# A change to a kernel

A Trainium2 kernel in Tile. Each change is traced through the code before it is run; then its result is given, and at the end why.

## The inputs

The reference program's inputs, by name, type and shape:

~~~text
x: float32 [8, 96, 64, 64]
L0_conv_in_proj_w: float32 [384, 96]
L0_conv_conv_w: float32 [192, 1, 4]
L0_conv_conv_b: float32 [192]
L0_conv_x_proj_w: float32 [38, 192]
L0_conv_dt_proj_w: float32 [192, 6]
L0_conv_dt_proj_b: float32 [192]
L0_conv_A_log: float32 [192, 16]
L0_conv_D: float32 [192]
L0_conv_out_proj_w: float32 [96, 192]
L0_conv_ln_gamma: float32 [96]
L0_conv_ln_beta: float32 [96]
L1_attn_Wqkv: float32 [96, 288]
L1_attn_bqkv: float32 [288]
L1_attn_Wff: float32 [96, 96]
L1_attn_bff: float32 [96]
L1_ffn_W1: float32 [384, 96]
L1_ffn_b1: float32 [384]
L1_ffn_W2: float32 [96, 384]
L1_ffn_b2: float32 [96]
~~~

## The kernel

This version passes the check below. Lines that stand in the diff are not repeated here, as marked.

~~~python
from contextlib import ExitStack
import concourse.bass as bass
import concourse.tile as tile
from concourse import mybir
from concourse.masks import make_identity
from concourse._compat import with_exitstack
F32 = mybir.dt.float32
F32R = mybir.dt.float32r
F16 = mybir.dt.float16
F8 = mybir.dt.float8e5
AF = mybir.ActivationFunctionType
ALU = mybir.AluOpType
C = 96
NS = 16
NJ = 3
NG = 4
NU = NJ * NG * 2
T = 512
# ... lines 19 to 50 stand in the diff
    ctx: ExitStack,
    tc: tile.TileContext,
    x: bass.AP,
    in_proj_w: bass.AP,
    conv_w: bass.AP,
    conv_b: bass.AP,
    x_proj_w: bass.AP,
    dt_proj_w: bass.AP,
    dt_proj_b: bass.AP,
    A_log: bass.AP,
    D: bass.AP,
    out_proj_w: bass.AP,
    ln_gamma: bass.AP,
    ln_beta: bass.AP,
    Wqkv: bass.AP,
    bqkv: bass.AP,
    Wff: bass.AP,
    bff: bass.AP,
    W1: bass.AP,
    b1: bass.AP,
    W2: bass.AP,
    b2: bass.AP,
    out: bass.AP,
):
    nc = tc.nc
    B, _, L = x.shape
    NP = B // 2
    NCH = L // T
    PSUM = bass.MemoryType.PSUM
    const = ctx.enter_context(tc.tile_pool(name="const", bufs=1))
    p1 = ctx.enter_context(tc.tile_pool(name="p1", bufs=1))
# ... lines 82 to 93 stand in the diff
        nc.gpsimd.affine_select(
            out=t, in_=t, pattern=[[-size, n], [0, size]], compare_op=ALU.is_ge,
            fill=0.0, base=0, channel_multiplier=1,
        )
        nc.gpsimd.affine_select(
            out=t, in_=t, pattern=[[size, n], [0, size]], compare_op=ALU.is_ge,
            fill=0.0, base=size - 1, channel_multiplier=-1,
        )
        return t.rearrange("p n s -> p (n s)")
    groups = blocks("groups", 3, 32, 1.0)
    heads = blocks("heads", 16, 6, 0.25)
# ... lines 105 to 111 stand in the diff
                nc.gpsimd.affine_select(
                    out=sn[rows], in_=sn[rows], pattern=[[-1, NG], [0, 32]],
                    compare_op=ALU.is_equal, fill=0.0, base=-(16 * b + 4 * g),
                    channel_multiplier=1,
                )
            nc.vector.tensor_copy(sel[64:128, g, b], sn[64:128].rearrange("p n e -> p (n e)"))
    ssum = const.tile([128, 32], F32, name="ssum")
    for n in range(NG):
        rows = slice(32 * n, 32 * n + 32)
        nc.vector.tensor_copy(ssum[rows], ident[rows, rows])
    gamma = const.tile([128, C], F32, name="gamma")
    nc.sync.dma_start(gamma, ln_gamma.unsqueeze(0).to_broadcast([128, C]))
    idb = const.tile([C + 1, C], F32, name="idb")
    nc.vector.tensor_copy(idb[0:C], ident[0:C, 0:C])
    nc.sync.dma_start(idb[C : C + 1], ln_beta.unsqueeze(0))
    xr = const.tile([C + 1, 2, T], F32, name="xr")
    nc.vector.memset(xr[C : C + 1], 1.0)
    cb = const.tile([128, NJ], F32, name="cb")
    dtb = const.tile([128, NJ], F32, name="dtb")
    dvec = const.tile([128, NJ], F32, name="dvec")
    aneg = const.tile([128, 2 * NJ, NG], F32, name="aneg")
    b1q = const.tile([128, 3], F32, name="b1q")
    b2q = const.tile([C, 1], F32, name="b2q")
    cw = const.tile([C, 2, 4], F32, name="cw")
    with nc.allow_non_contiguous_dma(reason="small per-channel vectors"):
        for h in range(2):
            rows = slice(64 * h, 64 * h + 64)
            nc.scalar.dma_start(cb[rows], conv_b.rearrange("(j p) -> p j", p=64))
# ... lines 140 to 150 stand in the diff
    nc.scalar.activation(aneg, aneg, AF.Exp)
    nc.vector.tensor_scalar_mul(aneg, aneg, -1.0)
    wk = const.tile([C, 4, 2 * C], F32, name="wk")
    wz = const.tile([C, 2 * C], F32, name="wz")
    xpT = const.tile([128, NJ, C], F32, name="xpT")
    dtT = const.tile([2 * RANK, NJ, 128], F32, name="dtT")
    woT = const.tile([128, NJ, C], F32, name="woT")
    dd = const.tile([128, NJ, 128], F32, name="dd")
    wqkv = const.tile([C + 1, 3 * C], F32, name="wqkv")
    wqT = const.tile([C, C + 1], F32, name="wqT")
    wff = const.tile([C, C], F32, name="wff")
    bffr = const.tile([C + 1, C], F32, name="bffr")
    w1T = const.tile([C, HID], F8, name="w1T")
    w2T = const.tile([128, 3, C], F8, name="w2T")
    nc.sync.dma_start(wqkv[0:C], Wqkv)
    nc.sync.dma_start(wqkv[C : C + 1], bqkv.unsqueeze(0))
# ... lines 167 to 179 stand in the diff
    ps = psum()
    for g in range(2):
        nc.tensor.transpose(ps[0:C, g * C : (g + 1) * C], wn[:, 2 + g, :], ident[0:C, 0:C])
    nc.vector.tensor_copy(wz, ps[0:C, 0 : 2 * C])
    xn = passing([C, NJ, 128], "xn")
    nc.vector.memset(xn, 0.0)
    dn = passing([128, NJ, 2 * RANK], "dn")
    nc.vector.memset(dn, 0.0)
    xsrc = x_proj_w.rearrange("r (j e) -> r j e", e=64)
    with nc.allow_non_contiguous_dma(reason="small weights"):
        for h in range(2):
            cols = slice(64 * h, 64 * h + 64)
            for to, of, n in ((0, 0, RANK), (32, RANK, NS), (64, RANK + NS, NS)):
                nc.sync.dma_start(
                    xn[to + n * h : to + n * h + n, :, cols], xsrc[of : of + n]
                )
            nc.scalar.dma_start(
                dn[cols, :, RANK * h : RANK * h + RANK],
                dt_proj_w.rearrange("(j p) r -> p j r", p=64),
            )
    for j in range(NJ):
        ps = psum()
        nc.tensor.transpose(ps[:, 0:C], xn[:, j, :], ident[0:C, 0:C])
        nc.tensor.transpose(ps[0 : 2 * RANK, C : C + 128], dn[:, j, :], ident)
        nc.vector.tensor_copy(xpT[:, j, :], ps[:, 0:C])
        nc.vector.tensor_copy(dtT[:, j, :], ps[0 : 2 * RANK, C : C + 128])
        nc.vector.tensor_scalar_mul(dd[:, j, :], ident, dvec[:, j : j + 1])
    on = passing([C, NJ, 2, 64], "on")
    for h in range(2):
        nc.sync.dma_start(on[:, :, h, :], out_proj_w.rearrange("c (j e) -> c j e", e=64))
    ps = psum()
    for j in range(NJ):
        nc.tensor.transpose(
            ps[:, j * C : (j + 1) * C], on[:, j].rearrange("p h e -> p (h e)"),
            ident[0:C, 0:C],
        )
    nc.vector.tensor_copy(woT.rearrange("p j c -> p (j c)"), ps[:, 0 : NJ * C])
    ps = psum()
    nc.tensor.transpose(ps[0:C, 0 : C + 1], wqkv[:, 0:C], ident[0 : C + 1, 0 : C + 1])
    nc.vector.tensor_copy(wqT, ps[0:C, 0 : C + 1])
    w1n = passing([128, 3, C], "w1n")
    nc.sync.dma_start(w1n, W1.rearrange("(m p) c -> p m c", p=128))
    ps = psum()
    for m in range(3):
        nc.tensor.transpose(ps[0:C, m * 128 : (m + 1) * 128], w1n[:, m, :], ident)
    nc.vector.tensor_copy(w1T, ps[0:C, 0:HID], saturate=False)
    w2n = passing([C, HID], "w2n")
    nc.sync.dma_start(w2n, W2)
    ps = psum()
    for m in range(3):
        nc.tensor.transpose(
            ps[:, m * C : (m + 1) * C], w2n[:, m * 128 : (m + 1) * 128], ident[0:C, 0:C]
        )
    nc.vector.tensor_copy(
        w2T.rearrange("p m c -> p (m c)"), ps[:, 0 : 3 * C], saturate=False
    )
    b8 = p2.tile([128, 4], F8, tag="qT", name="b8")
    nc.vector.tensor_copy(b8[:, 0:3], b1q, saturate=False)
    nc.vector.tensor_copy(b8[0:C, 3:4], b2q, saturate=False)
    nc.vector.tensor_copy(b1q, b8[:, 0:3])
# ... lines 240 to 250 stand in the diff
        nmr = p2.tile([128, n], F32, tag=f"nm{tag}", name="nm")
        st = p2.tile([128, n, 6], F32, tag=f"st{tag}", name="st")
        for i in range(n):
            nc.vector.bn_stats(st[:, i, :], src[:, i, :])
        for i in range(n):
            nc.vector.bn_aggr(mv[:, i, :], st[:, i, :])
        nc.gpsimd.tensor_scalar_mul(nmr, mv[:, :, 0], -1.0)
        rsqrt(rstd, mv[:, :, 1], 1e-5)
        nc.gpsimd.tensor_mul(nmr, nmr, rstd)
        return rstd, nmr
    def normalise(dst, src, norm, q):
# ... lines 262 to 310 stand in the diff
        h = 3 if c else 0
        if not c:
            nc.vector.memset(t[:, :, 0:3], 0.0)
        nc.sync.dma_start(
            t[:, :, 3 - h : T + 3],
            x[2 * p : 2 * p + 2, :, c * T - h : (c + 1) * T].rearrange("b c t -> c b t"),
        )
        x_next[p, c] = t
    def chain_p(p, c, s, after):
        rstd, nmr = gn[p]
        xt = x_next.pop((p, c))
        u = p1.tile([C, 2, T + 3], F32, tag="u", name="u")
        for b in range(2):
            nc.scalar.activation(
                u[:, b, :], xt[:, b, :], AF.Identity,
                bias=nmr[:, b : b + 1], scale=rstd[:, b : b + 1],
            )
        if c == 0:
            nc.vector.memset(u[:, :, 0:3], 0.0)
# ... lines 330 to 344 stand in the diff
                nc.tensor.matmul(
                    ps[64 * b : 64 * b + 64, :], lhsT=wz[:, 64 * j : 64 * j + 64],
# ... lines 347 to 411 stand in the diff
            for n in range(NG):
                nc.sync.dma_start(
                    t[32 * n : 32 * n + 32],
                    s[of][:, j, :].rearrange("(q e) t -> e q t", e=32),
                )
    def rows_b(s, g):
        t = s["b", g] = p2.tile([128, 2, T], F32, tag="bb", name="bb", bufs=NG)
        for n in range(NG):
            nc.sync.dma_start(
                t[32 * n : 32 * n + 32],
                s["bd"].rearrange("(b n) t -> n b t", b=2)[NG * g + n]
                .unsqueeze(0)
                .to_broadcast([32, 2, T]),
            )
    def where(u):
        return u // (2 * NG), (u // 2) % NG, u % 2
    def products_b(s, u):
        j, g, b = where(u)
        dbu = s["dbu", u] = p2.tile([128, 2, T], F32, tag="dbu", name="dbu", bufs=AHEAD + 1)
        nc.gpsimd.tensor_mul(
            dbu, s["du", j][:, 2 * b : 2 * b + 2, :],
            s["b", g][:, b, :].unsqueeze(1).to_broadcast([128, 2, T]),
# ... lines 434 to 440 stand in the diff
    def decay(s, u, h):
        j, g, b = where(u)
        da = s["da", u, h] = ps_all.tile([128, T], F32, tag="da", name="da", bufs=2)
        nc.scalar.activation(
            da, s["dl", j][:, 2 * b + h, :], AF.Exp, scale=aneg[:, 2 * j + h, g : g + 1]
        )
# ... lines 447 to 457 stand in the diff
                q = 64 * b + 32 * h
                nc.tensor.matmul(
# ... lines 460 to 467 stand in the diff
            return (s, v) if v < NU else (nxt, v - NU)
        if u:
            nc.scalar.copy(state["new"][:, u - 1, :], s.pop(("hs", u - 1))[:, :, T - 1])
        else:
            if prev is not None:
# ... lines 473 to 494 stand in the diff
            nc.vector.tensor_tensor_scan(
                hs[:, h, :], s.pop(("da", u, h)), dbu[:, h, :],
                0.0 if first else state["last"][:, u, h : h + 1], ALU.mult, ALU.add,
            )
# ... lines 499 to 524 stand in the diff
                nc.tensor.matmul(
                    ps[:, k * C : (k + 1) * C], lhsT=xr[:, b, k * 128 : (k + 1) * 128], rhs=idb,
# ... lines 527 to 559 stand in the diff
        norm = norm_stats(x1, 2 * NK, "x")
# ... lines 561 to 571 stand in the diff
                t = t1e[:, b * NK + k, :]
                nc.tensor.matmul(
                    ps[0 : C + 1, 0 : C + 1], lhsT=t, rhs=t, start=(k == 0), stop=(k == NK - 1)
                )
            return ps[0 : C + 1, 0 : C + 1]
        def collect(b, ps):
            if c == 0:
                nc.vector.tensor_copy(gram[p][:, b, :], ps)
            else:
# ... lines 581 to 589 stand in the diff
        kept[p, c] = (x1d, t1d)
# ... lines 591 to 630 stand in the diff
        x2 = p2.tile([128, NK, C], F32, tag=of_x2 or f"x2{b}", name="x2", bufs=bufs)
        tp = p2.tile([128, NK, C + 1], F32, tag=of_t1 or f"tp{b}", name="tp", bufs=bufs)
        nc.sync.dma_start(tp, t1d[:, blk, :])
        nc.sync.dma_start(x2, x1d[:, blk, :])
        yield
        ps = psum(bank)
        for k in range(NK):
            nc.tensor.transpose(ps[0 : C + 1, k * 128 : (k + 1) * 128], tp[:, k, :], ident)
        yield
        tT = p2.tile([C + 1, T], F32, tag="rows", name="tT")
        nc.scalar.copy(tT, ps[0 : C + 1, :])
        yield
        ps = psum(bank)
        for k in range(NK):
            nc.tensor.matmul(
                ps[:, k * C : (k + 1) * C], lhsT=tT[:, k * 128 : (k + 1) * 128],
                rhs=attn_w[p][:, b, :], start=True, stop=True,
            )
        yield
        x2f = x2.rearrange("p k c -> p (k c)")
# ... lines 651 to 656 stand in the diff
        yield
        ps = psum(bank)
        for k in range(NK):
            nc.tensor.transpose(ps[0:C, k * 128 : (k + 1) * 128], o2[:, k, :], ident)
        yield
        qT = p2.tile([C, T], F8, tag="qT", name="qT")
        nc.scalar.activation(qT, ps[0:C, :], AF.Copy, saturate=False)
        yield
        h8 = []
        h16 = []
        def hidden(m):
            ps = psum(bank)
            nc.tensor.matmul(
                ps, lhsT=w1T[:, m * 128 : (m + 1) * 128], rhs=qT, start=True, stop=True
            )
            return ps
        def rounded(m, ps):
            h16.append(p2.tile([128, T], F16, tag="h16", name="h16"))
            nc.scalar.copy(h16[m], ps)
# ... lines 676 to 684 stand in the diff
        rounded(0, ps)
        ps = hidden(1)
        yield
        rounded(1, ps)
        relu(0)
        ps = hidden(2)
        yield
        rounded(2, ps)
        relu(1)
        yield
        relu(2)
        yield
        ps = psum(bank)
        for m in range(3):
            nc.tensor.matmul(
                ps[0:C, :], lhsT=w2T[:, m, :], rhs=h8[0][:, m, :], start=(m == 0), stop=(m == 2)
            )
# ... lines 702 to 708 stand in the diff
        yield
        res = p2.tile([C, T], F32, tag="rows", name="res")
        nc.vector.tensor_add(res, ps[0:C, :], y16)
        nc.sync.dma_start(out[2 * p + b, :, c * T : (c + 1) * T], res)
    chunks = [(p, c) for p in range(NP) for c in range(NCH)]
    slots = [{} for _ in chunks]
# ... lines 715 to 721 stand in the diff
    for g in range(NG):
# ... lines 723 to 753 stand in the diff
            running[name] = gen
        if next(running[name], "end") == "end":
            del running[name]
    def run_out(gens, lag=0):
        waiting, gens, turn = list(gens), [], 0
        while waiting or gens:
            while waiting and turn >= 0:
                gens.append(waiting.pop(0))
                turn -= lag
            gens = [g for g in gens if next(g, "end") != "end"]
            turn += 1
    with tc.manual_schedule():
        for u in range(AHEAD):
            products_b(slots[0], u)
        for h in range(2):
            decay(slots[0], 0, h)
        rows_c(slots[0], 0)
        for i, (p, c) in enumerate(chunks):
            s = slots[i]
            prev = slots[i - 1] if i else None
            nxt = slots[i + 1] if i + 1 < N else None
            def steps(u):
                if u == 0:
                    spread(s, 1)
                if u == 2 * NG:
                    spread(s, 2)
# ... lines 780 to 804 stand in the diff
    "L0_conv_conv_w",
    "L0_conv_conv_b",
    "L0_conv_x_proj_w",
    "L0_conv_dt_proj_w",
    "L0_conv_dt_proj_b",
    "L0_conv_A_log",
    "L0_conv_D",
    "L0_conv_out_proj_w",
    "L0_conv_ln_gamma",
    "L0_conv_ln_beta",
    "L1_attn_Wqkv",
    "L1_attn_bqkv",
    "L1_attn_Wff",
    "L1_attn_bff",
    "L1_ffn_W1",
    "L1_ffn_b1",
    "L1_ffn_W2",
    "L1_ffn_b2",
]
def kernel(**inputs):
    import numpy as _np
    import concourse.bacc as _bacc
    import concourse.tile as _tile
    from concourse import mybir as _mybir
    from concourse.bass_utils import run_bass_kernel_spmd as _run
    nc = _bacc.Bacc("TRN2", target_bir_lowering=False, num_devices=1)
    shape = inputs["x"].shape
    flat = (shape[0], shape[1], shape[2] * shape[3])
    arrays, args = {}, []
    for name in _INS:
        a = _np.ascontiguousarray(inputs[name])
        if name == "x":
            a = a.reshape(flat)
        arrays[f"in_{name}_dram"] = a
        args.append(
            nc.dram_tensor(
                f"in_{name}_dram", a.shape, _mybir.dt.from_np(a.dtype), kind="ExternalInput"
            ).ap()
        )
    args.append(nc.dram_tensor("out_0_dram", flat, _mybir.dt.float32, kind="ExternalOutput").ap())
    with _tile.TileContext(nc) as tc:
        tile_mamba_linear_attention_ffn(tc, *args)
    r = _run(nc, [arrays], core_ids=[0])
    return r.results[0]["out_0_dram"].reshape(shape)
~~~

## The check

Each version is built for the chip and then run in the instruction-level simulator with its race detector on. The run must end, and the outputs must be finite and agree with the reference within bounds. A version can fail by a data race, a semaphore race, a deadlock, NaN or inf, wrong values, a read of memory that it has not written, or a refusal by the build. The simulator fills memory that was never written with NaN and refuses most reads of bytes that still belong to an earlier tile. Tile gives a tile its slot at its first write; tiles of one tag take their slots in the order in which the code first writes them, while other ready work may be reordered; a deadlock over slots is found when the kernel is built.

## Change 1, to the kernel above

~~~diff
--- before.py
+++ after.py
@@ -19,32 +19,33 @@
 NK = T // 128
 HID = 384
 RANK = 6
+ROWS_B = (16, 18, 20, 22)
 AHEAD = 3
 STEPS = {
-    0: "F0 F1 W1 W1",
-    1: "P W1 F0 F1",
-    2: "P F1 F0 E W1 Ga",
-    3: "W1 F0 E P F1",
-    4: "F0 E P F1 Ga Gb",
-    5: "F0 P F1",
-    6: "F0 P F1 W1 Gc",
-    7: "W1 W1 F0 P Gc",
-    8: "W1 F0 E P Gc",
-    9: "F0 P Gc",
-    10: "F0 P W1 Gc",
-    11: "E P W1 W1",
-    12: "E P W1 Gc",
-    13: "E P F1",
-    14: "Ga",
-    15: "E P F1",
-    16: "P F1",
-    17: "P E F1 F0",
-    18: "F1 E",
-    19: "E F0",
-    20: "E F0 F1",
-    21: "F0 F1",
-    22: "F0 F1 W0",
-    23: "F1 W0 W0",
+    0: "F0 F1",
+    1: "P F0 F1",
+    2: "F0 F1 E G0",
+    3: "F1 E P G6",
+    4: "E F1 P",
+    5: "F0 E P",
+    6: "F0 E P",
+    7: "E F0 P",
+    8: "E W0 F0 P",
+    9: "F0 F1 E W0 P G0 G1 G2 G3 G4 G5",
+    10: "P F0 W0",
+    11: "F0 E P W0 G6",
+    12: "W0 E P F0",
+    13: "F0 P W1 G6",
+    14: "E F1 F0 P W1 G6",
+    15: "F1 E F0 P W1 G5 G6",
+    16: "E F1 W1 G6",
+    17: "W1 G6 F1 P",
+    18: "F1 P",
+    19: "E F1 P",
+    20: "E F1 F0",
+    21: "E F1 P",
+    22: "E F1",
+    23: "E F0 F1 P",
 }
 @with_exitstack
 def tile_mamba_linear_attention_ffn(
@@ -82,12 +83,76 @@
     p2 = ctx.enter_context(tc.tile_pool(name="p2", bufs=2))
     dram = ctx.enter_context(tc.tile_pool(name="dram", bufs=2, space=bass.MemoryType.DRAM))
     ps_all = ctx.enter_context(tc.tile_pool(name="ps_all", bufs=1, space=PSUM))
+    def view(t, shape):
+        n = 1
+        for d in shape[1:]:
+            n *= d
+        t = t.rearrange("p a t -> p (a t)")[0 : shape[0], 0:n]
+        if len(shape) == 3:
+            t = t.rearrange("p (a b) -> p a b", a=shape[1])
+        elif len(shape) == 4:
+            t = t.rearrange("p (a b c) -> p a b c", a=shape[1], b=shape[2])
+        return t
     def psum(tag="mp"):
-        return ps_all.tile([128, T], F32, tag=tag, name=tag, bufs=2 if tag == "mp" else 1)
+        return ps_all.tile([128, T], F32, tag=tag, name=tag, bufs=2 if tag == "cc" else 1)
     ident = const.tile([128, 128], F32, name="ident")
     make_identity(nc, ident)
     mhalf = const.tile([128, 8], F32, name="mhalf")
     nc.vector.memset(mhalf, -0.5)
+    def rsqrt(out_, var, eps):
+        nc.gpsimd.tensor_scalar_add(out_, var, eps)
+        nc.gpsimd.tensor_tensor(
+            out_, out_, mhalf[0 : out_.shape[0], 0 : out_.shape[1]], op=ALU.pow
+        )
+    gn = {}
+    def chain_g(p, ahead=1):
+        st = p2.tile([C, 2, NCH, 6], F32, tag="gnst", name="gnst")
+        def load(c):
+            if ahead > 1:
+                t = p2.tile([128, 2, T], F32, tag="dbu", name="xg", bufs=AHEAD + 1)[0:C]
+            else:
+                t = p1.tile([C, 2, T], F32, tag="x1", name="xg")
+            nc.sync.dma_start(
+                t, x[2 * p : 2 * p + 2, :, c * T : (c + 1) * T].rearrange("b c t -> c b t")
+            )
+            return t
+        loaded = [load(c) for c in range(ahead)]
+        yield
+        for c in range(NCH):
+            t = loaded.pop(0)
+            for b in range(2):
+                nc.vector.bn_stats(st[:, b, c, :], t[:, b, :])
+            if c + ahead < NCH:
+                loaded.append(load(c + ahead))
+            yield
+        mv = p2.tile([C, 2, 2], F32, tag="gnmv", name="gnmv")
+        for b in range(2):
+            nc.vector.bn_aggr(mv[:, b, :], st[:, b].rearrange("p c s -> p (c s)"))
+        mean = p2.tile([C, 2], F32, tag="gnmean", name="gnmean")
+        rstd = p2.tile([C, 2], F32, tag="gnrstd", name="gnrstd")
+        dev = p2.tile([C, 2], F32, tag="gndev", name="gndev")
+        m0 = p2.tile([C, 2], F32, tag="gnm0", name="gnm0")
+        nmr = p2.tile([C, 2], F32, tag="gnnmr", name="gnnmr")
+        nc.vector.tensor_copy(m0, mv[:, :, 0])
+        yield
+        ps = psum("mE")
+        nc.tensor.matmul(ps[0:C, 0:2], lhsT=groups, rhs=m0, start=True, stop=True)
+        yield
+        nc.vector.tensor_scalar_mul(mean, ps[0:C, 0:2], 1.0 / 3.0)
+        nc.vector.tensor_sub(dev, m0, mean)
+        nc.vector.tensor_mul(dev, dev, dev)
+        nc.vector.tensor_add(dev, dev, mv[:, :, 1])
+        yield
+        ps = psum("mE")
+        nc.tensor.matmul(ps[0:C, 0:2], lhsT=groups, rhs=dev, start=True, stop=True)
+        yield
+        nc.vector.tensor_scalar_mul(dev, ps[0:C, 0:2], 1.0 / 3.0)
+        rsqrt(rstd, dev, 1e-5)
+        yield
+        nc.vector.scalar_tensor_tensor(nmr, mean, -1.0, rstd, ALU.mult, ALU.mult)
+        gn[p] = (rstd, nmr)
+    first_g = chain_g(0, AHEAD + 1)
+    next(first_g)
     def blocks(name, size, n, value):
         t = const.tile([C, n, size], F32, name=name)
         nc.vector.memset(t, value)
@@ -105,7 +170,7 @@
     sel = const.tile([128, NG, 2, 128], F32R, name="sel")
     for g in range(NG):
         for b in range(2):
-            sn = p2.tile([128, NG, 32], F32, tag="hs", name="sn", bufs=3)
+            sn = view(p2.tile([128, 2, T], F32, tag="hs", name="sn", bufs=2), [128, NG, 32])
             for q in range(2):
                 rows = slice(64 + 32 * q, 96 + 32 * q)
                 nc.vector.memset(sn[rows], 1.0)
@@ -140,11 +205,10 @@
             nc.scalar.dma_start(dtb[rows], dt_proj_b.rearrange("(j p) -> p j", p=64))
             nc.scalar.dma_start(dvec[rows], D.rearrange("(j p) -> p j", p=64))
         for n in range(NG):
-            for i in range(2 * NJ):
-                nc.scalar.dma_start(
-                    aneg[32 * n : 32 * n + 32, i, :],
-                    A_log[32 * i : 32 * i + 32].rearrange("e (g n) -> e g n", n=NG)[:, :, n],
-                )
+            nc.scalar.dma_start(
+                aneg[32 * n : 32 * n + 32],
+                A_log.rearrange("(i e) (g n) -> e i g n", e=32, n=NG)[:, :, :, n],
+            )
         nc.scalar.dma_start(b1q, b1.rearrange("(m p) -> p m", p=128))
         nc.scalar.dma_start(b2q, b2.unsqueeze(1))
         nc.scalar.dma_start(cw, conv_w.rearrange("(g p) o k -> p g (o k)", p=C))
@@ -167,13 +231,14 @@
     nc.sync.dma_start(wff, Wff)
     nc.sync.dma_start(bffr[C : C + 1], bff.unsqueeze(0))
     def passing(shape, name):
-        return p2.tile(shape, F32, tag="pr", name=name, bufs=4)
+        t = p2.tile([128, 2, T], F32, tag="pr", name=name, bufs=4)
+        return view(t, shape)
     wn = passing([C, 4, C], "wn")
     nc.sync.dma_start(wn, in_proj_w.rearrange("(g p) c -> p g c", p=C))
     for k in range(4):
         ps = psum()
         for g in range(2):
-            ws = p2.tile([C, C], F32, tag="hs", name="ws", bufs=3)
+            ws = view(p2.tile([128, 2, T], F32, tag="hs", name="ws", bufs=2), [C, C])
             nc.vector.tensor_scalar_mul(ws, wn[:, g, :], cw[:, g, k : k + 1])
             nc.tensor.transpose(ps[0:C, g * C : (g + 1) * C], ws, ident[0:C, 0:C])
         nc.vector.tensor_copy(wk[:, k, :], ps[0:C, 0 : 2 * C])
@@ -240,11 +305,6 @@
     nc.vector.tensor_copy(b2q, b8[0:C, 3:4])
     t1e = const.tile([128, 2 * NK, C + 1], F32, name="t1e")
     nc.vector.memset(t1e[:, :, C : C + 1], 1.0)
-    def rsqrt(out_, var, eps):
-        nc.gpsimd.tensor_scalar_add(out_, var, eps)
-        nc.gpsimd.tensor_tensor(
-            out_, out_, mhalf[0 : out_.shape[0], 0 : out_.shape[1]], op=ALU.pow
-        )
     def norm_stats(src, n, tag):
         mv = p2.tile([128, n, 2], F32, tag=f"mv{tag}", name="mv")
         rstd = p2.tile([128, n], F32, tag=f"rs{tag}", name="rs")
@@ -262,49 +322,6 @@
         nc.scalar.activation(
             dst, src, AF.Identity, bias=norm[1][:, q : q + 1], scale=norm[0][:, q : q + 1]
         )
-    gn = {}
-    def chain_g(p):
-        st = p2.tile([C, 2, NCH, 6], F32, tag="gnst", name="gnst")
-        def load(c):
-            t = p1.tile([C, 2, T], F32, tag="xg", name="xg")
-            nc.sync.dma_start(
-                t, x[2 * p : 2 * p + 2, :, c * T : (c + 1) * T].rearrange("b c t -> c b t")
-            )
-            return t
-        t = load(0)
-        yield
-        for c in range(NCH):
-            for b in range(2):
-                nc.vector.bn_stats(st[:, b, c, :], t[:, b, :])
-            if c + 1 < NCH:
-                t = load(c + 1)
-            yield
-        mv = p2.tile([C, 2, 2], F32, tag="gnmv", name="gnmv")
-        for b in range(2):
-            nc.vector.bn_aggr(mv[:, b, :], st[:, b].rearrange("p c s -> p (c s)"))
-        mean = p2.tile([C, 2], F32, tag="gnmean", name="gnmean")
-        rstd = p2.tile([C, 2], F32, tag="gnrstd", name="gnrstd")
-        dev = p2.tile([C, 2], F32, tag="gndev", name="gndev")
-        m0 = p2.tile([C, 2], F32, tag="gnm0", name="gnm0")
-        nmr = p2.tile([C, 2], F32, tag="gnnmr", name="gnnmr")
-        nc.vector.tensor_copy(m0, mv[:, :, 0])
-        yield
-        ps = psum("mE")
-        nc.tensor.matmul(ps[0:C, 0:2], lhsT=groups, rhs=m0, start=True, stop=True)
-        yield
-        nc.vector.tensor_scalar_mul(mean, ps[0:C, 0:2], 1.0 / 3.0)
-        nc.vector.tensor_sub(dev, m0, mean)
-        nc.vector.tensor_mul(dev, dev, dev)
-        nc.vector.tensor_add(dev, dev, mv[:, :, 1])
-        yield
-        ps = psum("mE")
-        nc.tensor.matmul(ps[0:C, 0:2], lhsT=groups, rhs=dev, start=True, stop=True)
-        yield
-        nc.vector.tensor_scalar_mul(dev, ps[0:C, 0:2], 1.0 / 3.0)
-        rsqrt(rstd, dev, 1e-5)
-        yield
-        nc.vector.scalar_tensor_tensor(nmr, mean, -1.0, rstd, ALU.mult, ALU.mult)
-        gn[p] = (rstd, nmr)
     x_next = {}
     def load_x(p, c):
         t = p1.tile([C, 2, T + 3], F32, tag="x", name="x")
@@ -330,15 +347,13 @@
         if after:
             load_x(*after)
         yield
-        def conv(j):
-            ps = psum()
-            for k in range(4):
+        def conv(j, ps, part):
+            for k in range(2 * part, 2 * part + 2):
                 for b in range(2):
                     nc.tensor.matmul(
                         ps[64 * b : 64 * b + 64, :], lhsT=wk[:, k, 64 * j : 64 * j + 64],
                         rhs=u[:, b, k : k + T], start=(k == 0), stop=(k == 3),
                     )
-            return ps
         def proj_z(j):
             ps = psum()
             for b in range(2):
@@ -347,65 +362,61 @@
                     rhs=u[:, b, 3 : T + 3], start=True, stop=True,
                 )
             return ps
-        ps = conv(0)
-        yield
-        xz = s["xz"] = p2.tile([128, 2 * NJ, T], F32, tag="xz", name="xz")
+        xm = zs = None
         for j in range(NJ):
-            nxt = conv(j + 1) if j + 1 < NJ else proj_z(0)
-            nc.scalar.activation(xz[:, j, :], ps, AF.Identity, bias=cb[:, j : j + 1])
-            ps = nxt
-            if j + 1 == NJ:
-                ps2 = proj_z(1)
+            if j:
+                nc.scalar.activation(xm[:, j - 1, :], ps, AF.Identity, bias=cb[:, j - 1 : j])
+            ps = psum()
+            conv(j, ps, 0)
             yield
-        nc.scalar.copy(xz[:, 3, :], ps)
-        nc.scalar.copy(xz[:, 4, :], ps2)
-        ps = proj_z(2)
-        yield
-        nc.scalar.copy(xz[:, 5, :], ps)
-        yield
-        nc.scalar.activation(xz, xz, AF.Silu)
+            conv(j, ps, 1)
+            yield
+            if not j:
+                xm = s["xm"] = p2.tile([128, NJ, T], F32, tag="xm", name="xm")
+        nc.scalar.activation(xm[:, NJ - 1, :], ps, AF.Identity, bias=cb[:, NJ - 1 : NJ])
+        zs = s["zs"] = p2.tile([128, NJ, T], F32, tag="zs", name="zs")
+        for j in range(NJ):
+            ps = proj_z(j)
+            yield
+            nc.scalar.copy(zs[:, j, :], ps)
+        yield
+        nc.scalar.activation(xm, xm, AF.Silu)
+        nc.scalar.activation(zs, zs, AF.Silu)
         yield
         dbl = p1.tile([64, T], F32, tag="dbl", name="dbl")
         ps = psum()
         for j in range(NJ):
             nc.tensor.matmul(
-                ps[0:C, :], lhsT=xpT[:, j, :], rhs=xz[:, j, :],
+                ps[0:C, :], lhsT=xpT[:, j, :], rhs=xm[:, j, :],
                 start=(j == 0), stop=(j == NJ - 1),
             )
         yield
         nc.scalar.copy(dbl, ps[0:64, :])
-        cs = s["cs"] = p2.tile([128, T], F32R, tag="cs", name="cs")
+        cs = s["cs"] = p2.tile([128, T], F32R, tag="cs", name="cs", bufs=1)
         nc.scalar.copy(cs[64:96], ps[64:96, :])
         nc.vector.tensor_sub(cs[96:128], ps[64:96, :], cs[64:96].bitcast(F32))
-        yield
         bd = s["bd"] = dram.tile([2 * NS, T], F32, tag="bd", name="bd")
         nc.sync.dma_start(bd, dbl[32:64, :])
-        pd = []
-        for j in range(2):
+        delta = p1.tile([128, NJ, T], F32, tag="u", name="delta")
+        for j in range(NJ):
             ps = psum()
             nc.tensor.matmul(
                 ps, lhsT=dtT[:, j, :], rhs=dbl[0 : 2 * RANK, :], start=True, stop=True
             )
-            pd.append(ps)
-        yield
-        delta = p1.tile([128, NJ, T], F32, tag="delta", name="delta")
-        for j in range(2):
-            nc.scalar.activation(delta[:, j, :], pd[j], AF.Identity, bias=dtb[:, j : j + 1])
-        ps = psum()
-        nc.tensor.matmul(ps, lhsT=dtT[:, 2, :], rhs=dbl[0 : 2 * RANK, :], start=True, stop=True)
-        yield
-        nc.scalar.activation(delta[:, 2, :], ps, AF.Identity, bias=dtb[:, 2:3])
-        yield
+            yield
+            nc.scalar.activation(delta[:, j, :], ps, AF.Identity, bias=dtb[:, j : j + 1])
         nc.scalar.activation(delta, delta, AF.Softplus)
         yield
         ld = s["ld"] = dram.tile([128, NJ, T], F32, tag="ld", name="ld")
-        nc.sync.dma_start(ld, delta)
-        du = p1.tile([128, NJ, T], F32, tag="du", name="du")
-        for j in range(NJ):
-            nc.gpsimd.tensor_mul(du[:, j, :], delta[:, j, :], xz[:, j, :])
-        yield
         lu = s["lu"] = dram.tile([128, NJ, T], F32, tag="lu", name="lu")
-        nc.sync.dma_start(lu, du)
+        for part in (slice(0, 1), slice(1, NJ)):
+            nc.sync.dma_start(ld[:, part, :], delta[:, part, :])
+            for j in range(NJ)[part]:
+                du = p2.tile([128, T], F32, tag="du1", name="du")
+                nc.gpsimd.tensor_mul(du, delta[:, j, :], xm[:, j, :])
+                nc.sync.dma_start(lu[:, j, :], du)
+            if not part.start:
+                yield
     def spread(s, j):
         for to, of in (("du", "lu"), ("dl", "ld")):
             t = s[to, j] = p2.tile([128, 4, T], F32, tag=to, name=to)
@@ -434,7 +445,7 @@
         )
     def rows_c(s, u):
         j, g, b = where(u)
-        cc = s["cc"] = ps_all.tile([128, T], F32, tag="cc", name="cc", bufs=1)
+        cc = s["cc", u] = ps_all.tile([128, T], F32, tag="cc", name="cc", bufs=2)
         nc.tensor.matmul(
             cc, lhsT=sel[64:128, g, b], rhs=s["cs"][64:128, :], start=True, stop=True
         )
@@ -447,11 +458,6 @@
     state = {}
     def sums(s, u):
         j, g, _ = where(u)
-        if g == 0:
-            s["y"] = ps_all.tile([128, T], F32, tag="y", name="y", bufs=1)
-            nc.tensor.matmul(
-                s["y"], lhsT=dd[:, j, :], rhs=s["xz"][:, j, :], start=True, stop=False
-            )
         for b in range(2):
             pr = s.pop(("pr", u - 1 + b))
             for h in range(2):
@@ -460,8 +466,13 @@
                     s["y"][q : q + 32, :], lhsT=ssum, rhs=pr[:, h, :],
                     start=False, stop=(g == NG - 1),
                 )
+    def skip(s, j):
+        s["y"] = ps_all.tile([128, T], F32, tag="y", name="y", bufs=1)
+        nc.tensor.matmul(
+            s["y"], lhsT=dd[:, j, :], rhs=s["xm"][:, j, :], start=True, stop=False
+        )
     def gate(s, j):
-        zs = s["xz"][:, NJ + j, :]
+        zs = s["zs"][:, j, :]
         nc.vector.tensor_mul(zs, s["y"], zs)
     def unit(s, prev, nxt, first, u, steps):
         def at(v):
@@ -473,22 +484,22 @@
                 nc.scalar.copy(state["new"][:, NU - 1, :], prev.pop(("hs", NU - 1))[:, :, T - 1])
             state["last"] = state.get("new")
             state["new"] = p2.tile([128, NU, 2], F32, tag="state", name="state")
-        if u % 2 == 0:
-            if u % (2 * NG) == 0:
-                if u or prev is not None:
-                    sums(s if u else prev, (u or NU) - 1)
-            else:
-                sums(s, u - 1)
+        to, v = at(u + 1)
+        if to is not None:
+            rows_c(to, v)
+        if u % 2 == 0 and (u or prev is not None):
+            sums(s if u else prev, (u or NU) - 1)
         if u % (2 * NG) == 1:
             if u > 1:
                 gate(s, u // (2 * NG) - 1)
             elif prev is not None:
                 gate(prev, NJ - 1)
+            skip(s, u // (2 * NG))
         steps(u)
         to, v = at(u + AHEAD)
         if to is not None:
             products_b(to, v)
-        hs = s["hs", u] = p2.tile([128, 2, T], F32, tag="hs", name="hs", bufs=3)
+        hs = s["hs", u] = p2.tile([128, 2, T], F32, tag="hs", name="hs", bufs=2)
         dbu = s.pop(("dbu", u))
         to, v = at(u + 1)
         for h in range(2):
@@ -499,26 +510,24 @@
             if to is not None:
                 decay(to, v, h)
         pr = s["pr", u] = p2.tile([128, 2, T], F32, tag="pr", name="pr", bufs=4)
-        nc.vector.tensor_mul(pr, hs, s["cc"].unsqueeze(1).to_broadcast([128, 2, T]))
-        if to is not None:
-            rows_c(to, v)
+        nc.vector.tensor_mul(
+            pr, hs, s.pop(("cc", u)).unsqueeze(1).to_broadcast([128, 2, T])
+        )
     gram = {}
     kept = {}
     def chain_e(p, c, s):
-        zs = s["xz"][:, NJ : 2 * NJ, :]
+        zs = s["zs"]
         o = t1e[:, :, 0:C]
         def half(t, b):
             return t[:, b * NK : (b + 1) * NK, :]
-        def project(b):
+        def project(b, ps, part):
             rows = slice(64 * b, 64 * b + 64)
-            ps = psum("mE")
-            for k in range(NK):
+            for k in range(2 * part, 2 * part + 2):
                 for j in range(NJ):
                     nc.tensor.matmul(
                         ps[:, k * C : (k + 1) * C], lhsT=zs[rows, j, k * 128 : (k + 1) * 128],
                         rhs=woT[rows, j, :], start=(j == 0), stop=(j == NJ - 1),
                     )
-            return ps[:, 0 : NK * C].rearrange("p (k c) -> p k c", c=C)
         def tokens(b):
             ps = psum("mE")
             for k in range(NK):
@@ -527,33 +536,38 @@
                     start=True, stop=True,
                 )
             return ps[:, 0 : NK * C].rearrange("p (k c) -> p k c", c=C)
-        def scaled(b):
+        def scale(dst, src, norm, part):
+            for i in range(2 * part, 2 * part + 2):
+                normalise(dst[:, i, :], src[:, i, :], norm, i)
+        def gains(b):
             nc.gpsimd.tensor_mul(
                 half(o, b), half(o, b), gamma.unsqueeze(1).to_broadcast([128, NK, C])
             )
-        ps = project(0)
         nc.sync.dma_start(
             xr[0:C], x[2 * p : 2 * p + 2, :, c * T : (c + 1) * T].rearrange("b c t -> c b t")
         )
-        yield
-        nc.scalar.copy(half(o, 0), ps)
-        ps = project(1)
-        yield
-        nc.scalar.copy(half(o, 1), ps)
-        yield
+        for b in range(2):
+            ps = psum("mE")
+            for part in range(2):
+                project(b, ps, part)
+                yield
+            nc.scalar.copy(half(o, b), ps[:, 0 : NK * C].rearrange("p (k c) -> p k c", c=C))
+            yield
         norm = norm_stats(o, 2 * NK, "o")
         yield
-        for i in range(NK):
-            normalise(o[:, i, :], o[:, i, :], norm, i)
-        yield
-        scaled(0)
+        scale(o, o, norm, 0)
+        yield
+        scale(o, o, norm, 1)
+        yield
+        gains(0)
         ps = tokens(0)
-        yield
-        for i in range(NK, 2 * NK):
-            normalise(o[:, i, :], o[:, i, :], norm, i)
-        scaled(1)
+        scale(o, o, norm, 2)
+        yield
+        scale(o, o, norm, 3)
         x1 = p1.tile([128, 2 * NK, C], F32, tag="x1", name="x1")
         nc.vector.tensor_add(half(x1, 0), ps, half(o, 0))
+        yield
+        gains(1)
         ps = tokens(1)
         yield
         nc.vector.tensor_add(half(x1, 1), ps, half(o, 1))
@@ -561,11 +575,9 @@
         yield
         x1d = dram.tile([128, 2 * NK, C], F32, tag="x1d", name="x1d", bufs=NCH + 4)
         nc.sync.dma_start(x1d, x1)
-        for i in range(NK):
-            normalise(t1e[:, i, 0:C], x1[:, i, :], norm, i)
-        yield
-        for i in range(NK, 2 * NK):
-            normalise(t1e[:, i, 0:C], x1[:, i, :], norm, i)
+        scale(o, x1, norm, 0)
+        scale(o, x1, norm, 1)
+        yield
         def products(b):
             ps = psum("mE")
             for k in range(NK):
@@ -581,9 +593,12 @@
                 nc.vector.tensor_add(gram[p][:, b, :], ps, gram[p][:, b, :])
         if c == 0:
             gram[p] = p2.tile([C + 1, 2, C + 1], F32, tag="gram", name="gram")
+        scale(o, x1, norm, 2)
         ps = products(0)
         yield
         collect(0, ps)
+        scale(o, x1, norm, 3)
+        yield
         ps = products(1)
         t1d = dram.tile([128, 2 * NK, C + 1], F32, tag="t1d", name="t1d", bufs=NCH + 4)
         nc.sync.dma_start(t1d, t1e)
@@ -591,40 +606,37 @@
         yield
         collect(1, ps)
     attn_w = {}
-    def chain_w(p):
-        w = attn_w[p] = p2.tile([C + 1, 2, C], F32, tag="attw", name="attw")
-        for b in range(2):
-            ps = psum("mF")
-            nc.tensor.matmul(
-                ps[0 : C + 1, 0:C], lhsT=gram[p][:, b, :], rhs=wqkv[:, C : 2 * C],
-                start=True, stop=True,
-            )
-            yield
-            gk = p1.tile([C + 1, C], F32, tag="gk", name="gk")
-            nc.vector.tensor_copy(gk, ps[0 : C + 1, 0:C])
-            yield
-            ps = psum("mF")
-            nc.tensor.matmul(
-                ps[0:C, 0:C], lhsT=wqkv[:, 2 * C : 3 * C], rhs=gk, start=True, stop=True
-            )
-            yield
-            kv = p1.tile([C, C], F32, tag="kv", name="kv")
-            nc.vector.tensor_mul(kv, ps[0:C, 0:C], heads)
-            yield
-            ps = psum("mF")
-            nc.tensor.matmul(ps[0:C, 0:C], lhsT=kv, rhs=wff, start=True, stop=True)
-            yield
-            kf = p1.tile([C, C], F32, tag="kf", name="kf")
-            nc.vector.tensor_copy(kf, ps[0:C, 0:C])
-            yield
-            ps = psum("mF")
-            nc.tensor.matmul(ps[0 : C + 1, 0:C], lhsT=wqT, rhs=kf, start=True, stop=True)
-            yield
-            nc.vector.tensor_copy(w[0:C, b, :], ps[0:C, 0:C])
-            nc.vector.tensor_add(w[C : C + 1, b, :], ps[C : C + 1, 0:C], bffr[C : C + 1, :])
-            if b == 0:
-                yield
-    def chain_f(p, c, b, bank, of_t1=None, of_x2=None):
+    def chain_w(p, b, bank):
+        if p not in attn_w:
+            attn_w[p] = p2.tile([C + 1, 2, C], F32, tag="attw", name="attw")
+        w = attn_w[p]
+        ps = psum(bank)
+        nc.tensor.matmul(
+            ps[0 : C + 1, 0:C], lhsT=gram[p][:, b, :], rhs=wqkv[:, C : 2 * C],
+            start=True, stop=True,
+        )
+        yield
+        gk = p1.tile([C + 1, C], F32, tag="gk", name="gk")
+        nc.vector.tensor_copy(gk, ps[0 : C + 1, 0:C])
+        ps = psum(bank)
+        nc.tensor.matmul(
+            ps[0:C, 0:C], lhsT=wqkv[:, 2 * C : 3 * C], rhs=gk, start=True, stop=True
+        )
+        yield
+        kv = p1.tile([C, C], F32, tag="kv", name="kv")
+        nc.vector.tensor_mul(kv, ps[0:C, 0:C], heads)
+        ps = psum(bank)
+        nc.tensor.matmul(ps[0:C, 0:C], lhsT=kv, rhs=wff, start=True, stop=True)
+        yield
+        kf = p1.tile([C, C], F32, tag="kf", name="kf")
+        nc.vector.tensor_copy(kf, ps[0:C, 0:C])
+        ps = psum(bank)
+        nc.tensor.matmul(ps[0 : C + 1, 0:C], lhsT=wqT, rhs=kf, start=True, stop=True)
+        yield
+        nc.vector.tensor_copy(w[0:C, b, :], ps[0:C, 0:C])
+        nc.vector.tensor_add(w[C : C + 1, b, :], ps[C : C + 1, 0:C], bffr[C : C + 1, :])
+    def chain_f(p, c, b, banks, of_t1=None, of_x2=None):
+        bank = banks[0]
         x1d, t1d = kept[p, c]
         blk = slice(b * NK, (b + 1) * NK)
         bufs = 4 if of_t1 else 1
@@ -651,6 +663,7 @@
         nc.vector.tensor_add(x2f, ps[:, 0 : NK * C], x2f)
         norm = norm_stats(x2, NK, f"f{b}")
         yield
+        bank = banks[1]
         o2 = p1.tile([128, NK, C], F32, tag="o2", name="o2")
         for k in range(NK):
             normalise(o2[:, k, :], x2[:, k, :], norm, k)
@@ -676,9 +689,12 @@
         def relu(m):
             if not m:
                 h8.append(p1.tile([128, 3, T], F8, tag="h8", name="h8"))
-            nc.gpsimd.tensor_scalar(
-                h16[m], h16[m], b1q[:, m : m + 1], 0.0, ALU.add, ALU.max
-            )
+            if of_t1:
+                nc.vector.tensor_scalar(
+                    h16[m], h16[m], b1q[:, m : m + 1], 0.0, ALU.add, ALU.max
+                )
+            else:
+                nc.scalar.activation(h16[m], h16[m], AF.Relu, bias=b1q[:, m : m + 1])
             nc.gpsimd.tensor_copy(h8[0][:, m, :], h16[m], saturate=False)
         ps = hidden(0)
         yield
@@ -702,7 +718,10 @@
         yield
         y16 = p1.tile([C, T], F16, tag="y16", name="y16")
         nc.scalar.copy(y16, ps[0:C, :])
-        nc.gpsimd.tensor_scalar(y16, y16, b2q, None, ALU.add)
+        if of_t1:
+            nc.vector.tensor_scalar(y16, y16, b2q, None, ALU.add)
+        else:
+            nc.scalar.activation(y16, y16, AF.Identity, bias=b2q)
         ps = psum(bank)
         for k in range(NK):
             nc.tensor.transpose(ps[0:C, k * 128 : (k + 1) * 128], x2[:, k, :], ident)
@@ -715,7 +734,7 @@
     N = len(chunks)
     LAG = NCH + 1
     load_x(0, 0)
-    for _ in chain_g(0):
+    for _ in first_g:
         pass
     for _ in chain_p(0, 0, slots[0], chunks[1]):
         pass
@@ -723,31 +742,31 @@
         rows_b(slots[0], g)
     spread(slots[0], 0)
     running = {}
+    running["P"] = chain_p(*chunks[1], slots[1], chunks[2])
+    for _ in range(5):
+        next(running["P"])
     def step(name, i, u):
         p, c = chunks[i]
+        if name[0] == "W" and c != 1 or name[0] == "G" and c != int(name[1]):
+            return
         if name[0] == "G":
-            when = {"a": c == 0, "b": 0 < c < NCH - 1, "c": c == NCH - 2}[name[1]]
-            if not when or p + 1 == NP:
-                return
             name = "G"
-        if name[0] == "W":
-            if p == 0 or c != int(name[1]):
-                return
-            name = "W"
         if name not in running:
             gen = None
-            if name == "P" and u == 1 and i + 1 < N:
-                after = chunks[i + 2] if i + 2 < N else None
-                gen = chain_p(*chunks[i + 1], slots[i + 1], after)
+            if name == "P" and u == 17 and i + 2 < N:
+                after = chunks[i + 3] if i + 3 < N else None
+                gen = chain_p(*chunks[i + 2], slots[i + 2], after)
             elif name == "E" and u == 2 and i:
                 gen = chain_e(*chunks[i - 1], slots[i - 1])
-            elif name == "F0" and u == 17 and i >= LAG:
-                gen = chain_f(*chunks[i - LAG], 0, "mF")
-            elif name == "F1" and u == 13 and i >= LAG:
-                gen = chain_f(*chunks[i - LAG], 1, "mE")
-            elif name == "W":
-                gen = chain_w(p - 1)
-            elif name == "G":
+            elif name == "F0" and u == 20 and i >= LAG:
+                gen = chain_f(*chunks[i - LAG], 1, ("mE", "mF"))
+            elif name == "F1" and u == 9 and i >= LAG:
+                gen = chain_f(*chunks[i - LAG], 0, ("mE", "mF"))
+            elif name == "W0" and u == 8 and p:
+                gen = chain_w(p - 1, 0, "mE")
+            elif name == "W1" and u == 13 and p:
+                gen = chain_w(p - 1, 1, "mp")
+            elif name == "G" and c == 0 and u == 2 and p + 1 < NP:
                 gen = chain_g(p + 1)
             if gen is None:
                 return
@@ -780,25 +799,27 @@
                 for name in STEPS[u].split():
                     step(name, i, u)
                 if nxt is not None:
-                    if u == 18:
-                        rows_b(nxt, 0)
+                    if u == 16:
                         spread(nxt, 0)
-                        rows_b(nxt, 1)
-                    if u in (20, 22):
-                        rows_b(nxt, u // 2 - 8)
+                    if u in ROWS_B:
+                        rows_b(nxt, ROWS_B.index(u))
             for u in range(NU):
                 unit(s, prev, nxt, c == 0, u, steps)
     s = slots[N - 1]
     sums(s, NU - 1)
     gate(s, NJ - 1)
-    run_out([running[name] for name in ("F0", "F1")])
     rest = [(p, c, b) for p in range(NP) for c in range(NCH) for b in range(2)]
     rest = rest[2 * (N - LAG) :]
     banks = ("mE", "mF", "cc", "y")
-    run_out([chain_e(*chunks[N - 1], s)])
-    run_out([chain_f(*r, banks[i % 4], "dbu", "pr") for i, r in enumerate(rest) if r[0] < NP - 1], 4)
-    run_out([chain_w(NP - 1)])
-    run_out([chain_f(*r, banks[i % 4], "dbu", "pr") for i, r in enumerate(rest) if r[0] == NP - 1], 4)
+    def tail_f(p):
+        return [
+            chain_f(*r, (banks[i % 4],) * 2, "dbu", "pr")
+            for i, r in enumerate(r for r in rest if r[0] == p)
+        ]
+    run_out([*running.values(), chain_e(*chunks[N - 1], s)])
+    run_out(tail_f(NP - 2), 4)
+    run_out([chain_w(NP - 1, b, banks[b]) for b in range(2)])
+    run_out(tail_f(NP - 1), 4)
 _INS = [
     "x",
     "L0_conv_in_proj_w",
~~~

### Trace

**Step 1. Inventory, in diff order.**
- `ROWS_B`, `STEPS`: new unit at which each chain P, E, F0, F1, W0, W1, G0 to G6 advances.
- `view`; `psum` now gives `mp` one bank and `cc` two.
- `rsqrt` and `chain_g` move up. `chain_g` tiles use `dbu` (first call) or p1 tag `x1`.
- `sn`, `ws`, `passing`: full-size tiles with views; `hs` goes to 2 buffers.
- `aneg`: four DMAs in place of 24.
- `chain_p`: split `conv`, `xz` becomes `xm` and `zs`, `cs` gets `bufs=1`, `delta` shares tag `u`, `du` becomes `du1`.
- `rows_c` keyed by unit; `skip` split from `sums`; `unit` calls `rows_c` first.
- `chain_e` regrouped; `chain_w` per b with a bank argument; `chain_f` with two banks and other engines.
- Driver: P starts at u 17 for chunk i+2, with five pre-run steps; the tail is regrouped.

**Step 2. PSUM count.** Tags are `mp` 1, `cc` 2, `da` 2, `y` 1, `mE` 1 and `mF` 1, which makes 8 banks of 2 KiB. The Trainium skill's PSUM page gives 8, so this fits.

**Step 3. Small constant tiles.** For `aneg`, `"(i e) (g n) -> e i g n"` sliced at n has shape [32, 6, 4], equal to `aneg[32*n:32*n+32]`. Row 32*i+e still lands at column i, so values hold. The source's last dim steps 4 elements inside `allow_non_contiguous_dma`. The Trainium skill does not say how many dims the builder takes here. `view` for [128, NG, 32] takes 128 of 1024 elements, and [C, 4, C] takes 384, both inside the tile.

**Step 4. First group norm.** `chain_g(0, AHEAD + 1)` loads 4 tiles of `dbu`, which has 4 buffers. Each later load follows the `bn_stats` of the oldest. `groups` is read only after `next(first_g)`, inside the later loop, when it exists. `mhalf` stands above. Closed.

**Step 5. `y`.** At u = 0 `sums(prev, 23)` ends the old tile. At u = 1 `gate(prev, 2)` reads it, then `skip(s, 0)` opens the new one with `start=True`. At u = 2 `sums` adds with `start=False`. The same holds at 8/9/10 and 16/17/18. The start matmul covers all 128 partitions and 512 columns, so the written-bits are right.

**Step 6. `cc`.** `rows_c(slots[0], 0)` runs before the loop. Unit u writes `cc` for u+1 before it pops `cc` for u. Two tiles are live with two buffers, and unit u's new tile needs only that unit u-1's product has read its own, which is earlier. Closed.

**Step 7. Counting P.** Resumptions of `chain_p`:
- 1 load.
- 2 to 7 the six conv halves.
- 8 `proj_z(0)`; 9 copy and `proj_z(1)`; 10 copy and `proj_z(2)`; 11 copy.
- 12 Silu; 13 the `xpT` matmuls.
- 14 `dbl`, `cs`, first delta matmul; 15, 16 the others.
- 17 Softplus; 18 and 19 the stores.

Five run in advance (`for _ in range(5)`). In steady state they fall at u 17, 18, 19, 21 and 23. In the next chunk P stands at u 1, 3, 4, and then every unit to 15, which is 14 places. 5 + 14 = 19, so the chain ends before the `spread(nxt, 0)` at u 16. The count agrees, and it fixes resumption 14 at u = 10.

**Step 8. `delta` on tag `u`.** `u` is last read by `proj_z(2)` at resumption 10, and `delta` is first written at 15. The next `u` comes at u 17, after resumption 19. In order. `xm` of chunk m+1 is first written at resumption 4 (u 21 of chunk m-1), after `skip(s, 2)` at u 17 last read `xm` of m-1. Also in order.

**Step 9. `cs` with one buffer.** Can the new `cs` be written while the old one is still needed? In chunk 0, P builds chunk 1. At u = 10 resumption 14 issues `nc.scalar.copy(cs[64:96], ps[64:96, :])`, the first write of chunk 1's `cs`. Its only slot holds chunk 0's `cs`. That tile is read by `rows_c(to, v)` with `rhs=s["cs"][64:128, :]`: unit 10 has issued the read for unit 11, unit 11 issues the one for 12, and unit 22 issues the one for 23. Twelve reads come later in the code.

Following the queues in code order:
- ScalarE: the `cs` copy waits for the matmul `rows_c(s, 23)` of unit 22. The PSUM page calls ScalarE's queue strict FIFO, so the `decay` calls behind it (for unit 11 on) wait too.
- VectorE: `tensor_tensor_scan` of unit 11 needs `da` for unit 11, which `decay` writes.
- TensorE: the next `psum()` in resumption 14 asks for `mp`, now one bank, still read by the blocked copy. Matmuls go in program order, so `rows_c` for unit 12 stands behind it.

The slot is released only by the unit 22 matmul, and that matmul is behind the blocked work. The cycle closes.

**Step 10. Could reordering break this cycle?** The loop stands in `tc.manual_schedule()`, whose body is not printed. Its name and the hand-made `STEPS` table indicate that code order is kept. Only if the builder hoisted twelve units of other work past the copy would the cycle open.

**Step 11. `zs`, two buffers.** In chunk m, `zs` of m+1 takes the slot of m-1. Its first write is at u 5 (resumption 9). `chain_e(m-1)` advances at u 2, 3, 4, 5, 6, and its fifth step, `project(1, ps, 1)` at u 6, still reads `zs` of m-1. The copy at u 5 waits for a u 6 matmul, which stands behind `proj_z(1)`, which waits for `mp` held by that copy. This is a second cycle, from chunk 1 on.

**Step 12. Tag `x1`.** NCH = 8 makes the G count come out: the six steps left after the last stats equal G6 at u 11, 13 to 17. At chunk c = 1, u 9, `load(2)` takes the single `x1` slot, and its `bn_stats` comes at c = 2, u 9. `chain_e` reaches `nc.vector.tensor_add(half(x1, 0), ...)`, its step 11, at u 14. That VectorE instruction waits for a `bn_stats` later on VectorE. A third cycle, if NP > 1.

**Step 13. Remaining places.** W0 advances at u 8 to 12, five steps, which completes it before F1 reads `attn_w` several resumptions after u 9. `relu` on ScalarE takes bias `b1q[:, m:m+1]`, a [128,1] operand, which is legal. The SBUF total is not formed here.

**Step 14. Weighing.** Three slots are reused before their last read in code order. The earliest met is `cs` in chunk 0 at u 10, on every run that keeps code order, and a cycle over slots is found at build. A refusal over space or the `aneg` pattern is possible but nothing printed shows it. The forecast is a deadlock over the `cs` slot.

Verdict before the run: it deadlocks (chance of passing: 9 in 100).

### Result

The version deadlocked.

~~~text
DeadlockException: Deadlock detected!
Tile dbu_748 (needed by I-749, InstTensorTensor from kernel.py::442) is waiting for a slot of tag 'dbu' (without tag= or offset=, a tile's tag is its name) of pool 'p2' (bufs=4); all of that tag's slots are held by dbu_648, dbu_678, dbu_704, dbu_731.
Tile cs_723 (needed by I-724, InstTensorCopy from kernel.py::396) is waiting for a slot of tag 'cs' (without tag= or offset=, a tile's tag is its name) of pool 'p2' (bufs=1); all of that tag's slots are held by cs_398.
Tile mp_729 (needed by I-730, InstMatmult from kernel.py::403) is waiting for a slot of tag 'mp' (without tag= or offset=, a tile's tag is its name) of pool 'ps_all' (bufs=1); all of that tag's slots are held by mp_696.
If the tiles on a line above must be live at the same time, raise bufs= for their tag or give some of them another tag.
  line 866, in kernel: with _tile.TileContext(nc) as tc:
~~~

## Trying a fix

Step 9 found it: `cs_723` waits for the one slot held by `cs_398`, and `mp_729` for `mp_696`, which the blocked copy reads. `cs` needs two buffers. The same slip stands at steps 11 and 12: `zs` needs a third buffer, and `xg` a tag apart from `x1`.

~~~diff
--- before.py
+++ after.py
@@ -112,5 +112,5 @@
                 t = p2.tile([128, 2, T], F32, tag="dbu", name="xg", bufs=AHEAD + 1)[0:C]
             else:
-                t = p1.tile([C, 2, T], F32, tag="x1", name="xg")
+                t = p1.tile([C, 2, T], F32, tag="xg", name="xg")
             nc.sync.dma_start(
                 t, x[2 * p : 2 * p + 2, :, c * T : (c + 1) * T].rearrange("b c t -> c b t")
@@ -375,5 +375,5 @@
                 xm = s["xm"] = p2.tile([128, NJ, T], F32, tag="xm", name="xm")
         nc.scalar.activation(xm[:, NJ - 1, :], ps, AF.Identity, bias=cb[:, NJ - 1 : NJ])
-        zs = s["zs"] = p2.tile([128, NJ, T], F32, tag="zs", name="zs")
+        zs = s["zs"] = p2.tile([128, NJ, T], F32, tag="zs", name="zs", bufs=3)
         for j in range(NJ):
             ps = proj_z(j)
@@ -393,5 +393,5 @@
         yield
         nc.scalar.copy(dbl, ps[0:64, :])
-        cs = s["cs"] = p2.tile([128, T], F32R, tag="cs", name="cs", bufs=1)
+        cs = s["cs"] = p2.tile([128, T], F32R, tag="cs", name="cs", bufs=2)
         nc.scalar.copy(cs[64:96], ps[64:96, :])
         nc.vector.tensor_sub(cs[96:128], ps[64:96, :], cs[64:96].bitcast(F32))
~~~

With these counts each new `cs` or `zs` takes a slot last read a chunk or more earlier, and the group-norm loads no longer hold the slot of `x1`. The patch adds 2048, 6144 and about 3072 bytes per partition; the printed tiles then total near 200000, below the earlier version's near 204000. A later `mE` or `mF` cycle remains possible, though a count of both in code order closes. Chance of passing: 83 in 100.

The patched version was refused by the build.

~~~text
ValueError: Unable to balance aps with more than 3 dims for APs aneg_157 and in_L0_conv_A_log_dram with shapes [32, 24, 1, 1] and [32, 6, 4, 1]; aps [[24, 32], [1, 24], [1, 1], [1, 1]] and [[16, 32], [512, 6], [4, 4], [1, 1]]
  Generated at kernel.py:208
  line 866, in kernel: with _tile.TileContext(nc) as tc:
~~~

### A second try, on top of the first

The first fault is gone and another that it hid now shows: no slot wait is reported, and the build refuses a DMA instead. The message names `aneg_157` and `in_L0_conv_A_log_dram`. The change folded six copies per n into one, whose source `A_log.rearrange("(i e) (g n) -> e i g n", e=32, n=NG)[:, :, :, n]` steps 16 over 32 rows, 512 over 6 blocks and 4 over 4 groups. None of these merge, since 6 blocks and 4 groups have steps 512 and 4, and the strided last dim brings the trailing `[1, 1]`, a fourth dim. The destination's `[1, 24]` merges but cannot help. A repair must drop one dim per copy. Looping over i, as the passing version did, leaves rows, groups and the unit dim. The other DMAs added by the change slice whole contiguous rows and keep to three.

~~~diff
--- before.py
+++ after.py
@@ -206,8 +206,9 @@
             nc.scalar.dma_start(dvec[rows], D.rearrange("(j p) -> p j", p=64))
         for n in range(NG):
-            nc.scalar.dma_start(
-                aneg[32 * n : 32 * n + 32],
-                A_log.rearrange("(i e) (g n) -> e i g n", e=32, n=NG)[:, :, :, n],
-            )
+            for i in range(2 * NJ):
+                nc.scalar.dma_start(
+                    aneg[32 * n : 32 * n + 32, i, :],
+                    A_log[32 * i : 32 * i + 32].rearrange("e (g n) -> e g n", n=NG)[:, :, n],
+                )
         nc.scalar.dma_start(b1q, b1.rearrange("(m p) -> p m", p=128))
         nc.scalar.dma_start(b2q, b2.unsqueeze(1))
~~~

Each copy now has 32 rows, 4 groups and the unit dim, the form that the passing version built, and the 24 copies write the same values to `aneg`. The slot cycles are no longer reported. What remains is the run itself: a race or a wrong value in the rearranged chains, none of which the code shows, and a refusal of some later instruction in the build. Chance of passing: 86 in 100.

The patched version passed the check.

The run confirms that the patched version builds and agrees with the reference; it was not run on a chip. The patch cures the slot cycle. It gives up single-buffered `cs`, the shared `x1` tag and the merged `aneg` load. The `zs` and `xg` edits were not tested alone; moving P in `STEPS` might also serve for `zs`. "a chunk or more earlier" is false: `cs` is reused 12 units after its last read, `zs` 23.

## Why change 1 failed

By the stated check, a tile takes its slot at its first write; Tile frees the slot only after all accesses of the tile. Here chunk 1's `cs` needed the one slot while reads of chunk 0's `cs` still stood behind it in code order. Before the change the same copy was protected by the pool's default of two buffers.

The second fault has its own rule, which comes from the build's refusal: the two sides of a DMA must balance in at most three dims. Before the change, one copy per block of 32 rows kept to that.

On a chip. The build stops while the instructions are being ordered, so no program exists and nothing reaches a chip.

The trace in hindsight. The forecast was right. Steps 7 and 9 decided it, and both recount correctly. Step 9 leaves out the nearer VectorE block: `nc.vector.tensor_sub(cs[96:128], ...)` stands before unit 10's scans, so it holds them up already. Step 10 rested on the unprinted body of `tc.manual_schedule()`; the result settles that no reordering opened this cycle.

The further cycles of steps 11 and 12 follow from code order. No run shows either alone, because the first stopped at `cs` and the first try mended all three at once. Step 3 left open how many dims the builder takes for `aneg`, and step 14 named a refusal there as possible. The first try did not split that copy, and its run was refused there.

To carry over. When a change to hand-scheduled chains cuts `bufs` for a tag, lets more tiles share it, or moves a first write or a last read, count the unit at which the next tile's first write is issued and compare it with the unit that issues the old tile's last read. Check also which in-order engines the waiting write would block. A deadlock can hide a later refusal, so count the dims of each merged DMA as well.
